# A change to a kernel

A Trainium2 kernel in Tile. Each change is traced through the code before it is run; then its result is given, and at the end why.

## The inputs

From the reference program:

~~~python
kernel_name = 'mk_conv_attn_hybrid_d2_conv_nchw96_f8f633'
~~~

The reference program's inputs, by name, type and shape:

~~~text
x: float32 [8, 96, 64, 64]
L0_conv_ln1_g: float32 [96]
L0_conv_ln1_b: float32 [96]
L0_conv_skip_scale: float32 [96]
L0_conv_ln2_g: float32 [96]
L0_conv_ln2_b: float32 [96]
L0_conv_skip_scale2: float32 [96]
L0_conv_in_proj_w: float32 [384, 96]
L0_conv_conv2d_w: float32 [192, 1, 3, 3]
L0_conv_conv2d_b: float32 [192]
L0_conv_x_proj_w: float32 [4, 38, 192]
L0_conv_dt_projs_w: float32 [4, 192, 6]
L0_conv_dt_projs_b: float32 [4, 192]
L0_conv_A_logs: float32 [768, 16]
L0_conv_Ds: float32 [768]
L0_conv_out_norm_g: float32 [192]
L0_conv_out_norm_b: float32 [192]
L0_conv_out_proj_w: float32 [96, 192]
L0_conv_cab_w1: float32 [32, 96, 3, 3]
L0_conv_cab_b1: float32 [32]
L0_conv_cab_w2: float32 [96, 32, 3, 3]
L0_conv_cab_b2: float32 [96]
L0_conv_ca_w1: float32 [3, 96, 1, 1]
L0_conv_ca_b1: float32 [3]
L0_conv_ca_w2: float32 [96, 3, 1, 1]
L0_conv_ca_b2: float32 [96]
L1_attn_Wqkv: float32 [96, 288]
L1_attn_bqkv: float32 [288]
L1_attn_Wff: float32 [96, 96]
L1_attn_bff: float32 [96]
L1_ffn_W1: float32 [384, 96]
L1_ffn_b1: float32 [384]
L1_ffn_W2: float32 [96, 384]
L1_ffn_b2: float32 [96]
~~~

## The kernel

This version passes the check below. Parts that the changes do not touch are left out, as marked.

~~~python
from contextlib import ExitStack
import numpy as np
import concourse.bass as bass
import concourse.tile as tile
from concourse import mybir
from concourse.masks import make_identity
F32 = mybir.dt.float32
F16 = mybir.dt.float16
BF16 = mybir.dt.bfloat16
F8 = mybir.dt.float8e5
AF = mybir.ActivationFunctionType
ALU = mybir.AluOpType
AX = mybir.AxisListType
PSUM = bass.MemoryType.PSUM
DRAM = bass.MemoryType.DRAM
B, C, H, W = 8, 96, 64, 64
L = H * W
NP = B // 2
DI = 192
NS = 16
K = 4
R = 6
G = 32
CH = 1024
NCH = L // CH
EPS = 1e-5
PR = 76
HD = 16
HID = 384
LN1G, LN1B, SKIP, LN2G, LN2B, SKIP2, CABB2, CAB2, BFF, B2 = range(10)
def phase_a(tc, a, xi_d, zs_d, inp_d, xd_d):
    nc = tc.nc
    with ExitStack() as ctx:
        cp = ctx.enter_context(tc.tile_pool(name="a_const", bufs=1))
        xp = ctx.enter_context(tc.tile_pool(name="a_x", bufs=2))
        sp = ctx.enter_context(tc.tile_pool(name="a_small", bufs=2))
        op = ctx.enter_context(tc.tile_pool(name="a_out", bufs=2))
        bp = ctx.enter_context(tc.tile_pool(name="a_big", bufs=1))
        ps = ctx.enter_context(tc.tile_pool(name="a_ps", bufs=6, space=PSUM))
        pst = ctx.enter_context(tc.tile_pool(name="a_pst", bufs=1, space=PSUM))
        ident = cp.tile([128, 128], F32, name="ident")
        make_identity(nc, ident)
        mean128 = cp.tile([128, 128], F32, name="mean128")
        nc.vector.memset(mean128, 1.0 / 128)
        vec = cp.tile([C, 10], F32, name="vec")
        nc.sync.dma_start(vec, a["vec96"])
        eps = cp.tile([128, 1], F32, name="eps")
        nc.vector.memset(eps, EPS)
        convb = cp.tile([128, 2], F32, name="convb")
        nc.sync.dma_start(convb, a["convb"])
        xwa = cp.tile([128, 2, PR], F32, name="xwa")
        nc.sync.dma_start(xwa, a["xwa"])
        xwb = cp.tile([64, 2, PR], F32, name="xwb")
        nc.sync.dma_start(xwb, a["xwb"])
        win = cp.tile([C, 2 * DI], F32, name="win")
        nc.sync.dma_start(win, a["winT"])
        wmain = cp.tile([C, 9, 128], F32, name="wmain")
        wmix = cp.tile([C, 9, 128], F32, name="wmix")
        nc.vector.memset(wmix, 0.0)
        with tc.tile_pool(name="a_cw", bufs=2) as cw:
            for t in range(9):
                tap = cw.tile([C, DI], F32, name="tap")
# ... lines 63 to 69 left out
        for i in range(2):
            pad = cp.tile([C, H + 2, W + 2], F32, name=f"pad{i}")
            nc.gpsimd.memset(pad, 0.0)
            pads.append(pad)
        for b in range(B):
            p, half = divmod(b, 2)
            xt = xp.tile([128, G, C], F32, name="xt")
            nc.sync.dma_start(xt, a["x"][b].rearrange("(g p c) -> p g c", p=128, c=C))
            st = sp.tile([128, G, 6], F32, name="st")
            tmv = sp.tile([128, G, 2], F32, name="tmv")
# ... lines 80 to 84 left out
            gps = pst.tile([128, 2, G], F32, name="gps")
            nc.tensor.matmul(gps[:, 0, :], mean128, tm, start=True, stop=True)
            gm = sp.tile([128, G], F32, name="gm")
            nc.vector.tensor_copy(gm, gps[:, 0, :])
            q = sp.tile([128, G], F32, name="q")
# ... lines 90 to 93 left out
            r = sp.tile([128, G], F32, name="r")
            nc.scalar.activation(r, gps[:, 1, :], AF.Sqrt, bias=eps)
            nc.vector.reciprocal(r, r)
            s = sp.tile([128, G], F32, name="s")
# ... lines 98 to 101 left out
            nc.vector.tensor_mul(s, s, r)
            def wide(v):
                return v.unsqueeze(2).to_broadcast([128, G, C])
            xn = xp.tile([128, G, C], F32, name="xn")
# ... lines 106 to 110 left out
            for j in range(8):
                tp = ps.tile([128, 512], F32, name="ps")
# ... lines 113 to 123 left out
                ti = ps.tile([128, 512], F32, name="ps")
# ... lines 125 to 128 left out
                if j % 4 == 0:
                    inp = op.tile([C, 2048], F32, name="inp")
# ... lines 131 to 134 left out
            xis = bp.tile([128, L], F32, name="xis")
            mix = bp.tile([128, L], F32, name="mix")
            xiw = bp.tile([128, L], F32, name="xiw")
            mixw = bp.tile([64, L], F32, name="mixw")
            def flipped(t, at):
                return t.rearrange("p (w h) -> p h w", h=H)[:, at.start // W : at.stop // W, :]
            for j in range(8):
                if j % 4 == 0:
                    zss = op.tile([128, 2048], F32, name="zss")
                at = slice(j * 512, j * 512 + 512)
                for w, dst, bias in ((wmain, xis, 0), (wmix, mix, 1)):
                    pc = ps.tile([128, 512], F32, name="ps")
                    for t in range(9):
                        dy, dx = divmod(t, 3)
                        nc.tensor.matmul(
                            pc.rearrange("p (h w) -> p h w", w=W),
                            w[:, t, :],
# ... lines 152 to 154 left out
                        )
                    nc.scalar.activation(dst[:, at], pc, AF.Silu, bias=convb[:, bias : bias + 1])
                pz = ps.tile([128, 512], F32, name="ps")
                nc.tensor.matmul(
                    pz.rearrange("p (h w) -> p h w", w=W),
                    win[:, DI : DI + 128],
                    pad[:, 8 * j + 1 : 8 * j + 9, 1 : W + 1],
                    start=True,
                    stop=True,
                )
                nc.scalar.activation(zss[:, (j % 4) * 512 : (j % 4) * 512 + 512], pz, AF.Silu)
                if j % 4 == 3:
                    cols = slice((j - 3) * 512, (j + 1) * 512)
                    nc.gpsimd.tensor_copy(
                        flipped(xiw, cols), xis[:, cols].rearrange("p (h w) -> p h w", w=W)
                    )
                    nc.gpsimd.tensor_copy(
                        flipped(mixw, cols), mix[0:64, cols].rearrange("p (h w) -> p h w", w=W)
                    )
                    nc.sync.dma_start(xi_d[0][p][half][:, cols], xis[:, cols])
                    nc.sync.dma_start(xi_d[0][p][2][rows, cols], mix[0:64, cols])
                    nc.sync.dma_start(zs_d[p][half][:, cols], zss)
                    nc.sync.dma_start(zs_d[p][2][rows, cols], mix[64:128, cols])
            nc.sync.dma_start(xi_d[1][p][half], xiw)
            nc.sync.dma_start(xi_d[1][p][2][rows, :], mixw)
            for o, main, rest in ((0, xis, mix), (1, xiw, mixw)):
                for j in range(8):
                    if j % 2 == 0:
                        xd = op.tile([PR, 1024], F32, name="xd")
                    at = slice(j * 512, j * 512 + 512)
                    px = ps.tile([128, 512], F32, name="ps")
                    nc.tensor.matmul(px[0:PR, :], xwa[:, o, :], main[:, at], start=True, stop=False)
                    nc.tensor.matmul(
                        px[0:PR, :], xwb[:, o, :], rest[0:64, at], start=False, stop=True
                    )
                    nc.vector.tensor_copy(xd[:, (j % 2) * 512 : (j % 2) * 512 + 512], px[0:PR, :])
                    if j % 2 == 1:
                        nc.sync.dma_start(xd_d[o][b][:, (j - 1) * 512 : (j + 1) * 512], xd)
def phase_s(tc, a, xi_d, xd_d, dl_d, du_d):
    nc = tc.nc
    with ExitStack() as ctx:
        cp = ctx.enter_context(tc.tile_pool(name="s_const", bufs=1))
        wp = ctx.enter_context(tc.tile_pool(name="s_w", bufs=3))
        ps = ctx.enter_context(tc.tile_pool(name="s_ps", bufs=4, space=PSUM))
        dtw = cp.tile([2 * R, K, 3, 128], F32, name="dtw")
        nc.sync.dma_start(dtw, a["dtw"])
        dtb = cp.tile([128, K, 3], F32, name="dtb")
        nc.sync.dma_start(dtb, a["dtb"])
        for p in range(NP):
            for o in range(2):
                for c in range(NCH):
                    at = slice(c * CH, c * CH + CH)
                    xs = []
                    for T in range(3):
                        t = wp.tile([128, CH], F32, name=f"xs{T}")
                        nc.sync.dma_start(t, xi_d[o][p][T][:, at])
                        xs.append(t)
                    for i in range(2):
                        k = o + 2 * i
                        st = wp.tile([2 * R, CH], F32, name="st")
                        r0 = 64 + R * i
                        for b in range(2):
                            nc.sync.dma_start(
                                st[R * b : R * b + R, :], xd_d[o][2 * p + b][r0 : r0 + R, at]
                            )
                        for T in range(3):
                            pd = ps.tile([128, CH], F32, name="ps")
                            for h in range(CH // 512):
                                hs = slice(h * 512, h * 512 + 512)
                                nc.tensor.matmul(
                                    pd[:, hs], dtw[:, k, T, :], st[:, hs], start=True, stop=True
                                )
                            dl = wp.tile([128, CH], F32, name="dl")
                            nc.scalar.activation(
                                dl, pd, AF.Softplus, bias=dtb[:, k, T : T + 1]
                            )
                            nc.sync.dma_start(dl_d[k][p][T][:, at], dl)
                            du = wp.tile([128, CH], F32, name="du")
                            nc.vector.tensor_mul(du, dl, xs[T])
                            part = wp.tile([128, 3, CH], BF16, name="part")
                            nc.scalar.copy(part[:, 0, :], du)
                            nc.vector.tensor_sub(du, du, part[:, 0, :])
                            nc.scalar.copy(part[:, 1, :], du)
                            nc.gpsimd.tensor_sub(part[:, 2, :], du, part[:, 1, :])
                            for s in range(3):
                                nc.sync.dma_start(
                                    du_d[k][p][T][:, 32 * s : 32 * s + 32, at], part[:, s, :]
                                )
class InOrder:
    def __init__(self, tc):
        self.tc, self.last = tc, None
    def matmul(self, *args, **kw):
        traced = self.tc.nc.cur_bb.bb.instructions
        n = len(traced)
        self.tc.nc.tensor.matmul(*args, **kw)
        for i in traced[n:]:
            if i.engine == mybir.EngineType.PE:
                if self.last is not None:
                    self.tc.add_manual_dep(
                        i,
                        self.last.name,
                        mybir.DependencyInfo(
                            mybir.DependencyClass.NoSync, mybir.DependencyReason.DATA
                        ),
                        reason="order",
                    )
                self.last = i
def phase_b(tc, a, xi_d, xd_d, dl_d, du_d, y_d):
    nc = tc.nc
    with ExitStack() as ctx:
        cp = ctx.enter_context(tc.tile_pool(name="b_const", bufs=1))
        bcp = ctx.enter_context(tc.tile_pool(name="b_bc", bufs=4))
        sp = ctx.enter_context(tc.tile_pool(name="b_s", bufs=8))
        wp = ctx.enter_context(tc.tile_pool(name="b_w", bufs=3))
        hcp = ctx.enter_context(tc.tile_pool(name="b_hc", bufs=8))
        ps = ctx.enter_context(tc.tile_pool(name="b_ps", bufs=3, space=PSUM))
        psy = ctx.enter_context(tc.tile_pool(name="b_psy", bufs=1, space=PSUM))
        sel = cp.tile([96, 4, 128], BF16, name="sel")
        with tc.tile_pool(name="b_tmp", bufs=1) as tp:
            self32 = tp.tile([96, 4, 128], F32, name="self32")
            nc.sync.dma_start(self32, a["sel"])
            nc.vector.tensor_copy(sel, self32)
        add = cp.tile([128, 4, 32], F32, name="add")
        nc.sync.dma_start(add, a["add"])
        am = cp.tile([128, K * 3 * 16], F32, name="am")
        nc.sync.dma_start(am, a["alog"])
        nc.scalar.activation(am, am, AF.Exp)
        nc.vector.tensor_scalar_mul(am, am, -1.0)
        dsk = cp.tile([128, K, 3], F32, name="dsk")
        nc.sync.dma_start(dsk, a["ds"])
        dsum = cp.tile([128, 3], F32, name="dsum")
        nc.vector.tensor_add(dsum, dsk[:, 0, :], dsk[:, 1, :])
        nc.vector.tensor_add(dsum, dsum, dsk[:, 2, :])
        nc.vector.tensor_add(dsum, dsum, dsk[:, 3, :])
        ys = [cp.tile([128, L], F32, name=f"y{T}") for T in range(3)]
        pe = InOrder(tc)
        halves = [slice(h * 512, h * 512 + 512) for h in range(CH // 512)]
        jobs = [
            (p, k, ci, T) for p in range(NP) for k in (1, 3, 0, 2)
            for ci in range(NCH) for T in range(3)
        ]
        units = [(job, q, j) for job in range(len(jobs)) for q in range(4) for j in range(4)]
        chunk, carries, bcs, S, pbs, hcs, yps = {}, {}, {}, {}, {}, {}, {}
        def where(job):
            p, k, ci, T = jobs[job]
            c = NCH - 1 - ci if k >= 2 else ci
            return p, k, ci, c, T, slice(c * CH, c * CH + CH)
        def load(job):
            p, k, ci, c, T, at = where(job)
            if T == 0:
                if ci == 0:
                    carries[p, k] = wp.tile([128, 3, 16], F32, name="carry", bufs=2)
                for b in range(2):
                    t = bcp.tile([128, 2, CH], F32, name="bc")
                    for i in range(2):
                        r0 = 32 * (k // 2) + 16 * i
                        nc.sync.dma_start(
                            t[:, i, :],
                            xd_d[k % 2][2 * p + b][r0 : r0 + 16, at]
                            .unsqueeze(1)
                            .to_broadcast([16, 8, CH]),
                        )
                    bcs[job // 3, b] = t
            for j in range(4):
                S[job, j] = sp.tile([96, CH], BF16, name="S")
                nc.sync.dma_start(S[job, j], du_d[k][p][T][j, :, at])
        def spread(u):
            job, q, j = units[u]
            if q == 0 and j == 0:
                load(job)
            pbs[u] = ps.tile([128, CH], F32, name="pb")
            for hs in halves:
                pe.matmul(pbs[u][:, hs], sel[:, q, :], S[job, j][:, hs], start=True, stop=True)
        def scan(u):
            job, q, j = units[u]
            p, k, ci, c, T, at = where(job)
            g = 4 * j + q
            step, last = (-1, 0) if k >= 2 else (1, CH - 1)
            m = bcs[job // 3, j // 2 if T == 2 else T]
            carry = carries[p, k][:, T, g : g + 1]
            dl = wp.tile([128, CH], F32, name="dl", bufs=4)
            nc.sync.dma_start(
                dl,
                dl_d[k][p][T][8 * g : 8 * g + 8, at].unsqueeze(0).to_broadcast([16, 8, CH]),
            )
            ai = (k * 3 + T) * 16 + g
            da = wp.tile([128, CH], F32, name="da")
            nc.scalar.activation(da, dl, AF.Exp, scale=am[:, ai : ai + 1])
            pb = pbs.pop(u)
            nc.vector.tensor_mul(pb, pb, m[:, 0, :])
            hh = wp.tile([128, CH], F32, name="hh")
            nc.vector.tensor_tensor_scan(
                hh[:, ::step], da[:, ::step], pb[:, ::step],
                0.0 if ci == 0 else carry, ALU.mult, ALU.add,
            )
            if ci < NCH - 1:
                nc.scalar.copy(carry, hh[:, last : last + 1])
            hc = hcp.tile([128, CH], F32, name="hc")
            nc.gpsimd.tensor_mul(hc, hh, m[:, 1, :])
            hcs[u] = hc
        def total(u):
            job, q, j = units[u]
            if q == 0:
                yps[job] = psy.tile([128, CH], F32, name="yp")
            for hs in halves:
                for i in range(4):
                    pe.matmul(
                        yps[job][32 * i : 32 * i + 32, hs], add[:, q, :],
                        hcs[u - 3 + i][:, hs],
                        start=(q == 0), stop=(q == 3),
                    )
            for i in range(4):
                hcs.pop(u - 3 + i)
            if q == 3:
                merge(job)
        def merge(job):
            p, k, ci, c, T, at = where(job)
            y, yp = ys[T], yps.pop(job)
            if k % 2:
                m = CH // H
                yv = y.rearrange("p (h w) -> p w h", w=W)[:, c * m : c * m + m, :]
                pv = yp.rearrange("p (w h) -> p w h", h=H)
                if k == 1:
                    nc.vector.tensor_copy(yv, pv)
                else:
                    nc.vector.tensor_add(yv, pv, yv)
                return
            if k == 0:
                xs = wp.tile([128, CH], F32, name="xs", bufs=2)
                nc.sync.dma_start(xs, xi_d[0][p][T][:, at])
                nc.vector.scalar_tensor_tensor(
                    y[:, at], xs, dsum[:, T : T + 1], y[:, at], ALU.mult, ALU.add
                )
            nc.vector.tensor_add(y[:, at], yp, y[:, at])
            if k == 2:
                nc.sync.dma_start(y_d[p][T][:, at], y[:, at])
        ahead = 3
        for u in range(ahead):
            spread(u)
        for u in range(len(units)):
            scan(u)
            if u + ahead < len(units):
                spread(u + ahead)
            if u % 4 == 0 and u > 0:
                total(u - 1)
        total(len(units) - 1)
def phase_c(tc, a, y_d, zs_d, inp_d, x1_d):
    nc = tc.nc
    with ExitStack() as ctx:
        cp = ctx.enter_context(tc.tile_pool(name="c_const", bufs=1))
        lp = ctx.enter_context(tc.tile_pool(name="c_load", bufs=3))
        wp = ctx.enter_context(tc.tile_pool(name="c_work", bufs=3))
        ps = ctx.enter_context(tc.tile_pool(name="c_ps", bufs=4, space=PSUM))
        lo, hi, whole = slice(0, 64), slice(64, 128), slice(0, 128)
        def ones(name, *blocks):
            t = cp.tile([128, 128], F32, name=name)
            nc.vector.memset(t, 0.0)
            for rows, columns in blocks:
                nc.vector.memset(t[rows, columns], 1.0)
            return t
        full = ones("full", (whole, whole))
        adds = {
# ... lines 417 to 424 left out
        eps = cp.tile([128, 1], F32, name="eps")
        nc.vector.memset(eps, EPS)
        vec = cp.tile([C, 10], F32, name="vec")
        nc.sync.dma_start(vec, a["vec96"])
        on = cp.tile([128, 2, 3], F32, name="on")
        nc.sync.dma_start(on, a["on"])
        wo = cp.tile([128, 3, C], F32, name="wo")
        nc.sync.dma_start(wo, a["woT"])
        for p in range(NP):
            for j in range(NCH):
                sl = slice(j * CH, j * CH + CH)
                yt, zt = [], []
                for T in range(3):
                    t = lp.tile([128, CH], F32, name=f"yt{T}")
                    nc.sync.dma_start(t, y_d[p][T][:, sl])
                    yt.append(t)
                    t = lp.tile([128, CH], F32, name=f"zt{T}")
                    nc.sync.dma_start(t, zs_d[p][T][:, sl])
                    zt.append(t)
                def sums(v, T):
                    t = ps.tile([128, CH], F32, name="ps")
                    for h in range(CH // 512):
                        hs = slice(h * 512, h * 512 + 512)
                        src = [q for q in range(3) if (T, q) in adds]
                        for q in src:
                            nc.tensor.matmul(
                                t[:, hs],
                                adds[T, q],
                                v[q][:, hs],
                                start=(q == src[0]),
                                stop=(q == src[-1]),
                            )
                    return t
                for T, t in enumerate([sums(yt, T) for T in range(3)]):
                    nc.vector.scalar_tensor_tensor(
# ... lines 460 to 462 left out
                for T in range(3):
                    t = wp.tile([128, CH], F32, name=f"sq{T}", bufs=2)
                    nc.scalar.activation(t, yt[T], AF.Square)
                    sq.append(t)
                for T in range(3):
                    v = sums(sq, T)
                    rs = wp.tile([128, CH], F32, name="rs")
# ... lines 470 to 480 left out
                for b in range(2):
                    inp = lp.tile([C, CH], F32, name="inp")
                    nc.sync.dma_start(inp, inp_d[2 * p + b][:, sl])
                    po = ps.tile([128, CH], F32, name="ps")
# ... lines 485 to 496 left out
def phase_d(tc, a, x1_d, out):
    nc = tc.nc
    with ExitStack() as ctx:
        cp = ctx.enter_context(tc.tile_pool(name="d_const", bufs=1))
        bp = ctx.enter_context(tc.tile_pool(name="d_big", bufs=2))
        b1p = ctx.enter_context(tc.tile_pool(name="d_big1", bufs=1))
        wp = ctx.enter_context(tc.tile_pool(name="d_work", bufs=2))
        ps = ctx.enter_context(tc.tile_pool(name="d_ps", bufs=3, space=PSUM))
        ps1 = ctx.enter_context(tc.tile_pool(name="d_ps1", bufs=1, space=PSUM))
        def load(name, shape):
            t = cp.tile(shape, F32, name=f"c_{name}")
            nc.sync.dma_start(t, a[name])
            return t
        ones = cp.tile([C, C], F32, name="ones")
        nc.vector.memset(ones, 1.0)
        eps = cp.tile([C, 1], F32, name="eps")
# ... lines 513 to 522 left out
        w1q = cp.tile([C, HID], F8, name="w1q")
        w2q = cp.tile([128, 3, C], F8, name="w2q")
        b1q = cp.tile([128, 3], F8, name="b1q")
        b2q = cp.tile([C, 1], F8, name="b2q")
        b1f = cp.tile([128, 3], F32, name="b1f")
        b2f = cp.tile([C, 1], F32, name="b2f")
# ... lines 529 to 537 left out
        for i in range(2):
            t = cp.tile([C, H + 2, W + 2], F32, name=f"pad{i}")
            nc.gpsimd.memset(t, 0.0)
            pads.append(t)
            t = cp.tile([96, H + 2, W + 2], F32, name=f"gpad{i}")
            nc.gpsimd.memset(t, 0.0)
            gpads.append(t)
        def halves():
            return [slice(h * 512, h * 512 + 512) for h in range(CH // 512)]
        def normalized(v):
            t = ps.tile([128, CH], F32, name="ps")
            for hs in halves():
                nc.tensor.matmul(t[0:C, hs], ones, v[:, hs], start=True, stop=True)
            xc = wp.tile([C, CH], F32, name="xc")
            nc.vector.scalar_tensor_tensor(xc, t[0:C, :], -1.0 / C, v, ALU.mult, ALU.add)
            sq = wp.tile([C, CH], F32, name="sq")
            nc.scalar.activation(sq, xc, AF.Square)
            t = ps.tile([128, CH], F32, name="ps")
            for hs in halves():
                nc.tensor.matmul(t[0:C, hs], ones, sq[:, hs], start=True, stop=True)
            rs = wp.tile([C, CH], F32, name="rs")
# ... lines 559 to 561 left out
        for b in range(B):
            pad, gpad = pads[b % 2], gpads[b % 2]
            x1 = bp.tile([C, L], F32, name="x1")
# ... lines 565 to 576 left out
            def conv(w, src, taps, j):
                t = ps.tile([128, CH], F32, name="ps")
# ... lines 579 to 599 left out
            cb = b1p.tile([C, L], F32, name="cb")
            part = wp.tile([C, NCH], F32, name="part")
# ... lines 602 to 608 left out
            pooled = wp.tile([C, 1], F32, name="pooled")
            nc.vector.tensor_reduce(pooled, part, AX.X, ALU.add)
            pa = ps1.tile([128, 2], F32, name="pa")
            nc.tensor.matmul(pa[0:3, 0:1], ca1, pooled, start=True, stop=True)
            s1 = wp.tile([3, 1], F32, name="s1")
            nc.scalar.activation(s1, pa[0:3, 0:1], AF.Relu, bias=cab1, scale=1.0 / L)
            nc.tensor.matmul(pa[0:C, 1:2], ca2, s1, start=True, stop=True)
            s2 = wp.tile([C, 1], F32, name="s2")
            nc.scalar.activation(s2, pa[0:C, 1:2], AF.Sigmoid, bias=vec[:, CAB2 : CAB2 + 1])
            tn = b1p.tile([C + 1, L], F32, name="tn")
            nc.vector.memset(tn[C : C + 1, :], 1.0)
            vk = ps1.tile([128, C], F32, name="vk")
            for j in range(NCH):
                at = slice(j * CH, j * CH + CH)
                xin = wp.tile([C, CH], F32, name="xin")
# ... lines 624 to 631 left out
                for i in range(CH // 256):
                    pk = ps.tile([128, 2, 512], F32, name="ps")
                    kv = wp.tile([128, 2, 2 * C], F32, name="kv")
# ... lines 635 to 650 left out
            vkm = wp.tile([C, C], F32, name="vkm")
            nc.vector.tensor_mul(vkm, vk[0:C, :], hmask)
            pm = ps1.tile([128, C], F32, name="vk")
            nc.tensor.matmul(pm[0:C, :], vkm, wff, start=True, stop=True)
            mm = wp.tile([C, C], F32, name="mm")
            nc.vector.tensor_copy(mm, pm[0:C, :])
            for j in range(NCH):
                at = slice(j * CH, j * CH + CH)
                pq = ps.tile([128, CH], F32, name="ps")
                for h, hs in enumerate(halves()):
                    t0 = j * CH + h * 512
                    nc.tensor.matmul(
                        pq[0:C, hs], wqkv[:, 0:C], tn[:, t0 : t0 + 512], start=True, stop=True
                    )
                qt = wp.tile([C, CH], F32, name="qt")
                nc.scalar.copy(qt, pq[0:C, :])
                pt = ps.tile([128, CH], F32, name="ps")
                for hs in halves():
                    nc.tensor.matmul(pt[0:C, hs], mm, qt[:, hs], start=True, stop=True)
                t1 = x1[:, at]
                nc.vector.scalar_tensor_tensor(
                    t1, pt[0:C, :], vec[:, BFF : BFF + 1], t1, ALU.add, ALU.add
                )
                xc, rs = normalized(t1)
                x8 = wp.tile([C, CH], F8, name="x8")
                nc.vector.tensor_tensor(x8, xc, rs, ALU.mult, saturate=False)
                h8 = wp.tile([128, 3, CH], F8, name="h8")
                for i in range(3):
                    ph = ps.tile([128, CH], F32, name="ps")
                    for hs in halves():
                        nc.tensor.matmul(
                            ph[:, hs], w1q[:, i * 128 : i * 128 + 128], x8[:, hs],
                            start=True, stop=True,
                        )
                    h16 = wp.tile([128, CH], F16, name="h16")
                    nc.scalar.copy(h16, ph)
                    nc.vector.tensor_scalar(
                        h16, h16, b1f[:, i : i + 1], 0.0, ALU.add, ALU.max
                    )
                    nc.vector.tensor_copy(h8[:, i, :], h16, saturate=False)
                po = ps.tile([128, CH], F32, name="ps")
                for hs in halves():
                    for i in range(3):
                        nc.tensor.matmul(
                            po[0:C, hs], w2q[:, i, :], h8[:, i, hs],
                            start=(i == 0), stop=(i == 2),
                        )
                o16 = wp.tile([C, CH], F16, name="o16")
                nc.scalar.copy(o16, po[0:C, :])
                nc.vector.tensor_scalar(o16, o16, b2f, None, ALU.add)
                nc.gpsimd.tensor_add(t1, t1, o16)
            nc.sync.dma_start(out[b], x1)
def block(tc, a, out):
    with tc.tile_pool(name="dram", bufs=1, space=DRAM) as dp:
        def pairs(name):
            return [
                [dp.tile([128, L], F32, name=f"{name}{p}_{T}") for T in range(3)]
                for p in range(NP)
            ]
        zs_d, y_d = pairs("zs"), pairs("y")
        xi_d = [pairs(f"xi{o}") for o in range(2)]
        dl_d = [pairs(f"dl{k}") for k in range(K)]
        du_d = [
            [
                [dp.tile([4, 96, L], BF16, name=f"du{k}_{p}_{T}") for T in range(3)]
                for p in range(NP)
            ]
            for k in range(K)
        ]
        xd_d = [[dp.tile([PR, L], F32, name=f"xd{o}_{b}") for b in range(B)] for o in range(2)]
        inp_d = [dp.tile([C, L], F32, name=f"inp{b}") for b in range(B)]
        x1_d = [dp.tile([C, L], F32, name=f"x1_{b}") for b in range(B)]
        phase_a(tc, a, xi_d, zs_d, inp_d, xd_d)
        phase_s(tc, a, xi_d, xd_d, dl_d, du_d)
        phase_b(tc, a, xi_d, xd_d, dl_d, du_d, y_d)
        phase_c(tc, a, y_d, zs_d, inp_d, x1_d)
        phase_d(tc, a, x1_d, out)
def layouts(i):
    i = {n: np.asarray(v) for n, v in i.items()}
    l0 = {n[8:]: v for n, v in i.items() if n.startswith("L0_conv_")}
    f = np.float32
    def tiles(v):
        m = np.concatenate([v[..., 128:], v[..., 128:]], -1)
        return np.moveaxis(np.stack([v[..., :128], v[..., :128], m], -1), -2, 0)
    xpw = l0["x_proj_w"]
    xw = np.zeros((DI, 2, PR), f)
    dtw = np.zeros((2 * R, K, 3, 128), f)
    parts = (
        (0, slice(0, 128), 0, slice(0, 128)),
        (1, slice(0, 128), 1, slice(0, 128)),
        (2, slice(0, 64), 0, slice(128, 192)),
        (2, slice(64, 128), 1, slice(128, 192)),
    )
    for k in range(K):
        i0, o = divmod(k, 2)
        xw[:, o, 32 * i0 : 32 * i0 + 32] = xpw[k, R:].T
        xw[:, o, 64 + R * i0 : 64 + R * i0 + R] = xpw[k, :R].T
        for T, rows, b, ch in parts:
            dtw[R * b : R * b + R, k, T, rows] = l0["dt_projs_w"][k, ch, :].T
    sel = np.zeros((3, 4, 8, 4, NS, 8), f)
    add = np.zeros((NS, 8, 4, 4, 8), f)
    for q in range(4):
        for d in range(8):
            sel[:, q, d, q, :, d] = 1
            add[:, d, q, q, d] = 1
    alog = tiles(np.moveaxis(l0["A_logs"].reshape(K, DI, NS), 2, 1))
    alog = alog.reshape(16, 8, K, NS, 3).transpose(3, 1, 2, 4, 0)
# ... lines 758 to 771 left out
    out = {
# ... lines 773 to 778 left out
        "xwb": xw[128:],
        "dtw": dtw,
        "sel": sel.reshape(96, 4, 128),
        "add": add.reshape(128, 4, 32),
        "dtb": tiles(l0["dt_projs_b"]),
        "alog": alog.reshape(128, -1),
        "ds": tiles(l0["Ds"].reshape(K, DI)),
        "on": tiles(np.stack([l0["out_norm_g"], l0["out_norm_b"]])),
        "woT": woT,
        "cabw1": np.tile(l0["cab_w1"].transpose(1, 2, 3, 0).reshape(C, 9, 32), (1, 1, 3)),
        "cabw2": l0["cab_w2"].transpose(2, 1, 3, 0).reshape(96, 3, C),
        "cabb1": np.tile(l0["cab_b1"].reshape(32, 1), (3, 1)),
# ... lines 791 to 801 left out
def kernel(**inputs):
# ... lines 803 to 806 left out
    for name, v in layouts(inputs).items():
        arrays[f"in_{name}"] = v
        args[name] = nc.dram_tensor(
            f"in_{name}", v.shape, mybir.dt.from_np(v.dtype), kind="ExternalInput"
        ).ap()
    out = nc.dram_tensor("out", (B, C, L), F32, kind="ExternalOutput").ap()
# ... lines 813 to 817 left out
~~~

## The check

Each version is built for the chip and then run in the instruction-level simulator with its race detector on. The run must end, and the outputs must be finite and agree with the reference within bounds. A version can fail by a data race, a semaphore race, a deadlock, NaN or inf, wrong values, a read of memory that it has not written, or a refusal by the build. The simulator fills memory that was never written with NaN and refuses most reads of bytes that still belong to an earlier tile. Tile gives a tile its slot at its first write; tiles of one tag take their slots in the order in which the code first writes them, while other ready work may be reordered; a deadlock over slots is found when the kernel is built.

## Change 1, to the kernel above

~~~diff
--- before.py
+++ after.py
@@ -190,56 +190,6 @@
                     nc.vector.tensor_copy(xd[:, (j % 2) * 512 : (j % 2) * 512 + 512], px[0:PR, :])
                     if j % 2 == 1:
                         nc.sync.dma_start(xd_d[o][b][:, (j - 1) * 512 : (j + 1) * 512], xd)
-def phase_s(tc, a, xi_d, xd_d, dl_d, du_d):
-    nc = tc.nc
-    with ExitStack() as ctx:
-        cp = ctx.enter_context(tc.tile_pool(name="s_const", bufs=1))
-        wp = ctx.enter_context(tc.tile_pool(name="s_w", bufs=3))
-        ps = ctx.enter_context(tc.tile_pool(name="s_ps", bufs=4, space=PSUM))
-        dtw = cp.tile([2 * R, K, 3, 128], F32, name="dtw")
-        nc.sync.dma_start(dtw, a["dtw"])
-        dtb = cp.tile([128, K, 3], F32, name="dtb")
-        nc.sync.dma_start(dtb, a["dtb"])
-        for p in range(NP):
-            for o in range(2):
-                for c in range(NCH):
-                    at = slice(c * CH, c * CH + CH)
-                    xs = []
-                    for T in range(3):
-                        t = wp.tile([128, CH], F32, name=f"xs{T}")
-                        nc.sync.dma_start(t, xi_d[o][p][T][:, at])
-                        xs.append(t)
-                    for i in range(2):
-                        k = o + 2 * i
-                        st = wp.tile([2 * R, CH], F32, name="st")
-                        r0 = 64 + R * i
-                        for b in range(2):
-                            nc.sync.dma_start(
-                                st[R * b : R * b + R, :], xd_d[o][2 * p + b][r0 : r0 + R, at]
-                            )
-                        for T in range(3):
-                            pd = ps.tile([128, CH], F32, name="ps")
-                            for h in range(CH // 512):
-                                hs = slice(h * 512, h * 512 + 512)
-                                nc.tensor.matmul(
-                                    pd[:, hs], dtw[:, k, T, :], st[:, hs], start=True, stop=True
-                                )
-                            dl = wp.tile([128, CH], F32, name="dl")
-                            nc.scalar.activation(
-                                dl, pd, AF.Softplus, bias=dtb[:, k, T : T + 1]
-                            )
-                            nc.sync.dma_start(dl_d[k][p][T][:, at], dl)
-                            du = wp.tile([128, CH], F32, name="du")
-                            nc.vector.tensor_mul(du, dl, xs[T])
-                            part = wp.tile([128, 3, CH], BF16, name="part")
-                            nc.scalar.copy(part[:, 0, :], du)
-                            nc.vector.tensor_sub(du, du, part[:, 0, :])
-                            nc.scalar.copy(part[:, 1, :], du)
-                            nc.gpsimd.tensor_sub(part[:, 2, :], du, part[:, 1, :])
-                            for s in range(3):
-                                nc.sync.dma_start(
-                                    du_d[k][p][T][:, 32 * s : 32 * s + 32, at], part[:, s, :]
-                                )
 class InOrder:
     def __init__(self, tc):
         self.tc, self.last = tc, None
@@ -259,16 +209,19 @@
                         reason="order",
                     )
                 self.last = i
-def phase_b(tc, a, xi_d, xd_d, dl_d, du_d, y_d):
+def phase_b(tc, a, xi_d, xd_d, dl_d, du_d, ya_d, ys_d, y_d):
     nc = tc.nc
     with ExitStack() as ctx:
         cp = ctx.enter_context(tc.tile_pool(name="b_const", bufs=1))
         bcp = ctx.enter_context(tc.tile_pool(name="b_bc", bufs=4))
-        sp = ctx.enter_context(tc.tile_pool(name="b_s", bufs=8))
+        sp = ctx.enter_context(tc.tile_pool(name="b_s", bufs=4))
         wp = ctx.enter_context(tc.tile_pool(name="b_w", bufs=3))
         hcp = ctx.enter_context(tc.tile_pool(name="b_hc", bufs=8))
+        yp_ = ctx.enter_context(tc.tile_pool(name="b_y", bufs=3))
+        gp = ctx.enter_context(tc.tile_pool(name="b_bg", bufs=2))
         ps = ctx.enter_context(tc.tile_pool(name="b_ps", bufs=3, space=PSUM))
         psy = ctx.enter_context(tc.tile_pool(name="b_psy", bufs=1, space=PSUM))
+        psg = ctx.enter_context(tc.tile_pool(name="b_psg", bufs=1, space=PSUM))
         sel = cp.tile([96, 4, 128], BF16, name="sel")
         with tc.tile_pool(name="b_tmp", bufs=1) as tp:
             self32 = tp.tile([96, 4, 128], F32, name="self32")
@@ -286,22 +239,86 @@
         nc.vector.tensor_add(dsum, dsk[:, 0, :], dsk[:, 1, :])
         nc.vector.tensor_add(dsum, dsum, dsk[:, 2, :])
         nc.vector.tensor_add(dsum, dsum, dsk[:, 3, :])
-        ys = [cp.tile([128, L], F32, name=f"y{T}") for T in range(3)]
+        dtw = cp.tile([2 * R, K, 3, 128], F32, name="dtw")
+        nc.sync.dma_start(dtw, a["dtw"])
+        dtb = cp.tile([128, K, 3], F32, name="dtb")
+        nc.sync.dma_start(dtb, a["dtb"])
+        yps = psy.tile([128, 2, 256], F32, name="yp")
         pe = InOrder(tc)
         halves = [slice(h * 512, h * 512 + 512) for h in range(CH // 512)]
         jobs = [
             (p, k, ci, T) for p in range(NP) for k in (1, 3, 0, 2)
             for ci in range(NCH) for T in range(3)
         ]
-        units = [(job, q, j) for job in range(len(jobs)) for q in range(4) for j in range(4)]
-        chunk, carries, bcs, S, pbs, hcs, yps = {}, {}, {}, {}, {}, {}, {}
+        units = [(job, j, q) for job in range(len(jobs)) for j in range(4) for q in range(4)]
+        carries, bcs, S, dls, sts, pbs, hcs = {}, {}, {}, {}, {}, {}, {}
         def where(job):
             p, k, ci, T = jobs[job]
             c = NCH - 1 - ci if k >= 2 else ci
             return p, k, ci, c, T, slice(c * CH, c * CH + CH)
-        def load(job):
+        def steps(job):
             p, k, ci, c, T, at = where(job)
             if T == 0:
+                sts[job // 3] = gp.tile([2 * R, CH], F32, name="st", bufs=1)
+                r0 = 64 + R * (k // 2)
+                for b in range(2):
+                    nc.sync.dma_start(
+                        sts[job // 3][R * b : R * b + R, :],
+                        xd_d[k % 2][2 * p + b][r0 : r0 + R, at],
+                    )
+            xs = gp.tile([128, CH], F32, name="xs")
+            nc.sync.dma_start(xs, xi_d[k % 2][p][T][:, at])
+            yield
+            dl = gp.tile([128, CH], F32, name="dls")
+            for hs in halves:
+                pd = psg.tile([128, 512], F32, name="pg")
+                pe.matmul(
+                    pd, dtw[:, k, T, :], sts[job // 3][:, hs], start=True, stop=True
+                )
+                nc.scalar.activation(dl[:, hs], pd, AF.Softplus, bias=dtb[:, k, T : T + 1])
+                yield
+            du = gp.tile([128, CH], F32, name="du", bufs=1)
+            nc.gpsimd.tensor_mul(du, dl, xs)
+            nc.sync.dma_start(dl_d[k][p][T][:, at], dl)
+            yield
+            part = gp.tile([128, 3, CH], BF16, name="part", bufs=1)
+            nc.scalar.copy(part[:, 0, :], du)
+            yield
+            nc.gpsimd.tensor_sub(du, du, part[:, 0, :])
+            yield
+            nc.scalar.copy(part[:, 1, :], du)
+            yield
+            nc.gpsimd.tensor_sub(part[:, 2, :], du, part[:, 1, :])
+            yield
+            for s in range(3):
+                nc.sync.dma_start(du_d[k][p][T][:, 32 * s : 32 * s + 32, at], part[:, s, :])
+            yield
+        def join(p):
+            for T in range(3):
+                yc = gp.tile([128, L], F32, name="yc", bufs=1)
+                nc.sync.dma_start(yc, ys_d[1][p][T])
+                ycv = yc.rearrange("p (w h) -> p h w", h=H)
+                for c in range(NCH):
+                    at = slice(c * CH, c * CH + CH)
+                    rows = slice(c * CH // W, (c + 1) * CH // W)
+                    xs = gp.tile([128, CH], F32, name="jx")
+                    nc.sync.dma_start(xs, xi_d[0][p][T][:, at])
+                    yr = gp.tile([128, CH], F32, name="jy")
+                    nc.sync.dma_start(yr, ys_d[0][p][T][:, at])
+                    yield
+                    nc.scalar.mul(xs, xs, dsum[:, T : T + 1])
+                    yield
+                    nc.gpsimd.tensor_add(yr, yr, xs)
+                    yield
+                    yv = yr.rearrange("p (h w) -> p h w", w=W)
+                    nc.gpsimd.tensor_add(yv, yv, ycv[:, rows, :])
+                    yield
+                    nc.sync.dma_start(y_d[p][T][:, at], yr)
+                    yield
+        def fetch(u):
+            job, j, q = units[u]
+            p, k, ci, c, T, at = where(job)
+            if j == 0 and q == 0 and T == 0:
                 if ci == 0:
                     carries[p, k] = wp.tile([128, 3, 16], F32, name="carry", bufs=2)
                 for b in range(2):
@@ -315,33 +332,34 @@
                             .to_broadcast([16, 8, CH]),
                         )
                     bcs[job // 3, b] = t
-            for j in range(4):
+            if q == 0:
                 S[job, j] = sp.tile([96, CH], BF16, name="S")
                 nc.sync.dma_start(S[job, j], du_d[k][p][T][j, :, at])
+            g = 4 * j + q
+            dls[u] = wp.tile([128, CH], F32, name="dl", bufs=5)
+            nc.sync.dma_start(
+                dls[u],
+                dl_d[k][p][T][8 * g : 8 * g + 8, at].unsqueeze(0).to_broadcast([16, 8, CH]),
+            )
+        def weight(u):
+            job, j, q = units[u]
+            return bcs[job // 3, j // 2 if job % 3 == 2 else job % 3]
         def spread(u):
-            job, q, j = units[u]
-            if q == 0 and j == 0:
-                load(job)
+            job, j, q = units[u]
             pbs[u] = ps.tile([128, CH], F32, name="pb")
             for hs in halves:
                 pe.matmul(pbs[u][:, hs], sel[:, q, :], S[job, j][:, hs], start=True, stop=True)
         def scan(u):
-            job, q, j = units[u]
+            job, j, q = units[u]
             p, k, ci, c, T, at = where(job)
             g = 4 * j + q
             step, last = (-1, 0) if k >= 2 else (1, CH - 1)
-            m = bcs[job // 3, j // 2 if T == 2 else T]
             carry = carries[p, k][:, T, g : g + 1]
-            dl = wp.tile([128, CH], F32, name="dl", bufs=4)
-            nc.sync.dma_start(
-                dl,
-                dl_d[k][p][T][8 * g : 8 * g + 8, at].unsqueeze(0).to_broadcast([16, 8, CH]),
-            )
             ai = (k * 3 + T) * 16 + g
             da = wp.tile([128, CH], F32, name="da")
-            nc.scalar.activation(da, dl, AF.Exp, scale=am[:, ai : ai + 1])
+            nc.scalar.activation(da, dls.pop(u), AF.Exp, scale=am[:, ai : ai + 1])
             pb = pbs.pop(u)
-            nc.vector.tensor_mul(pb, pb, m[:, 0, :])
+            nc.vector.tensor_mul(pb, pb, weight(u)[:, 0, :])
             hh = wp.tile([128, CH], F32, name="hh")
             nc.vector.tensor_tensor_scan(
                 hh[:, ::step], da[:, ::step], pb[:, ::step],
@@ -350,54 +368,80 @@
             if ci < NCH - 1:
                 nc.scalar.copy(carry, hh[:, last : last + 1])
             hc = hcp.tile([128, CH], F32, name="hc")
-            nc.gpsimd.tensor_mul(hc, hh, m[:, 1, :])
+            nc.gpsimd.tensor_mul(hc, hh, weight(u)[:, 1, :])
             hcs[u] = hc
         def total(u):
-            job, q, j = units[u]
-            if q == 0:
-                yps[job] = psy.tile([128, CH], F32, name="yp")
-            for hs in halves:
+            job, j, q = units[u]
+            p, k, ci, c, T, at = where(job)
+            yp = yps[:, j % 2, :]
+            for n in range(4):
                 for i in range(4):
                     pe.matmul(
-                        yps[job][32 * i : 32 * i + 32, hs], add[:, q, :],
-                        hcs[u - 3 + i][:, hs],
-                        start=(q == 0), stop=(q == 3),
-                    )
+                        yp[32 * i : 32 * i + 32, :], add[:, n, :],
+                        hcs[u - 3 + n][:, 256 * i : 256 * i + 256],
+                        start=(n == 0), stop=(n == 3),
+                    )
+            for n in range(4):
+                hcs.pop(u - 3 + n)
+            y = yp_.tile([128, 256], F32, name="y")
+            o = k % 2
+            if k < 2:
+                nc.scalar.copy(y, yp)
+                nc.sync.dma_start(ya_d[o][p][T][c, j], y)
+                return
+            prev = yp_.tile([128, 256], F32, name="prev")
+            nc.sync.dma_start(prev, ya_d[o][p][T][c, j])
+            nc.vector.tensor_add(y, yp, prev)
             for i in range(4):
-                hcs.pop(u - 3 + i)
-            if q == 3:
-                merge(job)
-        def merge(job):
-            p, k, ci, c, T, at = where(job)
-            y, yp = ys[T], yps.pop(job)
-            if k % 2:
-                m = CH // H
-                yv = y.rearrange("p (h w) -> p w h", w=W)[:, c * m : c * m + m, :]
-                pv = yp.rearrange("p (w h) -> p w h", h=H)
-                if k == 1:
-                    nc.vector.tensor_copy(yv, pv)
-                else:
-                    nc.vector.tensor_add(yv, pv, yv)
-                return
-            if k == 0:
-                xs = wp.tile([128, CH], F32, name="xs", bufs=2)
-                nc.sync.dma_start(xs, xi_d[0][p][T][:, at])
-                nc.vector.scalar_tensor_tensor(
-                    y[:, at], xs, dsum[:, T : T + 1], y[:, at], ALU.mult, ALU.add
+                nc.sync.dma_start(
+                    ys_d[o][p][T][
+                        32 * j : 32 * j + 32, c * CH + 256 * i : c * CH + 256 * i + 256
+                    ],
+                    y[32 * i : 32 * i + 32, :],
                 )
-            nc.vector.tensor_add(y[:, at], yp, y[:, at])
-            if k == 2:
-                nc.sync.dma_start(y_d[p][T][:, at], y[:, at])
-        ahead = 3
+        def beside():
+            for job in range(2, len(jobs)):
+                yield 0, job - 1, steps(job)
+                p, k, ci, T = jobs[job]
+                if p > 0 and k == 1 and ci == 1 and T == 0:
+                    yield job, len(jobs), join(p - 1)
+        todo = [g for g in beside()]
+        for job in range(2):
+            for _ in steps(job):
+                pass
+        ahead, early = 3, 4
+        def finish(before):
+            for g in [g for g in todo if g[1] < before]:
+                for _ in g[2]:
+                    pass
+                todo.remove(g)
+        for u in range(early):
+            fetch(u)
         for u in range(ahead):
             spread(u)
         for u in range(len(units)):
+            if u + early < len(units):
+                if (u + early) % 16 == 0:
+                    finish((u + early) // 16)
+                fetch(u + early)
             scan(u)
             if u + ahead < len(units):
                 spread(u + ahead)
             if u % 4 == 0 and u > 0:
                 total(u - 1)
+            else:
+                while todo:
+                    for g in todo:
+                        if g[0] <= u // 16 and (g[1] <= u // 16 + 1 or g[1] == len(jobs)):
+                            break
+                    else:
+                        break
+                    if next(g[2], g) is not g:
+                        break
+                    todo.remove(g)
         total(len(units) - 1)
+        for _ in join(NP - 1):
+            pass
 def phase_c(tc, a, y_d, zs_d, inp_d, x1_d):
     nc = tc.nc
     with ExitStack() as ctx:
@@ -708,6 +752,14 @@
                 for p in range(NP)
             ]
         zs_d, y_d = pairs("zs"), pairs("y")
+        ys_d = [pairs(f"ys{o}") for o in range(2)]
+        ya_d = [
+            [
+                [dp.tile([NCH, 4, 128, 256], F32, name=f"ya{o}_{p}_{T}") for T in range(3)]
+                for p in range(NP)
+            ]
+            for o in range(2)
+        ]
         xi_d = [pairs(f"xi{o}") for o in range(2)]
         dl_d = [pairs(f"dl{k}") for k in range(K)]
         du_d = [
@@ -721,8 +773,7 @@
         inp_d = [dp.tile([C, L], F32, name=f"inp{b}") for b in range(B)]
         x1_d = [dp.tile([C, L], F32, name=f"x1_{b}") for b in range(B)]
         phase_a(tc, a, xi_d, zs_d, inp_d, xd_d)
-        phase_s(tc, a, xi_d, xd_d, dl_d, du_d)
-        phase_b(tc, a, xi_d, xd_d, dl_d, du_d, y_d)
+        phase_b(tc, a, xi_d, xd_d, dl_d, du_d, ya_d, ys_d, y_d)
         phase_c(tc, a, y_d, zs_d, inp_d, x1_d)
         phase_d(tc, a, x1_d, out)
 def layouts(i):
~~~

### Trace

1. The hunks, in order.
- Hunk 1 removes `phase_s`, its pools and its writes of `dl_d` and `du_d`.
- Hunk 2 adds `ya_d` and `ys_d` to the signature, lowers `b_s` from 8 to 4, and adds SBUF pools `b_y` (3) and `b_bg` (2) and a PSUM pool `b_psg` (1). `b_ps` stays at `bufs=3`.
- Hunk 3 drops the `ys` tiles, loads `dtw` and `dtb`, makes one `yps` of `[128, 2, 256]`, and reorders units to `(job, j, q)`. It adds the generators `steps` (tags `st`, `xs`, `dls`, `pg`, `du`, `part`) and `join` (tags `yc`, `jx`, `jy`), and turns `load` into `fetch`.
- Hunk 4 loads `S` at `q == 0`, moves the `dl` load into `fetch` with `bufs=5`, and adds `weight`.
- Hunk 5 rewrites `total` to accumulate over `n` into `yps[:, j % 2, :]`, stores through `ya_d` and `ys_d`, removes `merge`, and adds the interleaving loop.
- Hunks 6 and 7 add the DRAM tiles `ys_d` and `ya_d` and remove the call of `phase_s`.

2. PSUM banks. Does the new pool fit? The Trainium skill, page "PSUM — Partial Sum Buffer", gives 8 banks of 2 KiB per partition.
- `pb` is `[128, 1024]` fp32, 4096 bytes, 2 banks. Three slots take 6 banks.
- Before the change `yp` was 4096 bytes, 2 banks, so the total was 8.
- After it `yps` is 2 × 256 × 4 = 2048 bytes, 1 bank, and `pg` is 512 × 4 = 2048 bytes, 1 bank.
- The total is 6 + 1 + 1 = 8 banks, which fits exactly.

3. SBUF in `phase_b`, per partition, in KiB. All pools but `b_tmp` enter the same `ExitStack`, so they are open together. Does the sum fit?
- `b_bc`: `bc` is 2 × 1024 × 4 = 8, times 4 slots gives 32.
- `b_s`: `S` is 1024 × 2 bytes = 2, times 4 gives 8.
- `b_w`: `dl` 4 × 5 = 20, `da` 4 × 3 = 12, `hh` 4 × 3 = 12, and `carry` 192 bytes × 2 = 0.4. The sum is 44.4.
- `b_hc`: 4 × 8 = 32.
- `b_y`: `y` 1 × 3 and `prev` 1 × 3 give 6.
- `b_bg`: `st` 4 × 1, `xs` 4 × 2 = 8, `dls` 8, `du` 4, `part` 3 × 1024 × 2 bytes = 6, `yc` 16, `jx` 8, `jy` 8. The sum is 62.
- `b_const`: `sel` 1, `add` 0.5, `am` 0.75, `dtw` 4 × 3 × 128 × 4 bytes = 6, and the small tiles under 0.2. The sum is about 8.4.
- `b_tmp`: 2, for a short time.

The total is 32 + 8 + 44.4 + 32 + 6 + 62 + 8.4 + 2 = about 195. The Trainium skill, page "SBUF — State Buffer", gives about 208 KiB usable. The margin is 13 KiB, and space does not stop the build.

4. Accumulation in `total`. Both halves of `yps` lie in one bank. For `n = 0`, four matmuls with `start=True` write quadrants `i = 0..3`. The PSUM page states that such a matmul clears the written-bits, not the data, over the bank on the quadrants it writes, so the four groups are independent. Then `n = 1..3` add. `pe.matmul` chains the matmuls in traced order, so the group for `j + 1` starts after the group for `j` has issued its last matmul. The other half keeps its data. Its reader, `nc.scalar.copy(y, yp)` or `tensor_add(y, yp, prev)`, shares the bank with the next group, and Tile serializes same-bank pairs of two engines within one tile. All these matmuls contract over 128 partitions, so no two row tiles meet. The `tensor_add` has one PSUM input.

5. Indices. With `u % 4 == 0`, `total(u - 1)` has `q = 3`, and `hcs[u - 3 + n]` holds `g = 4j + n`. `add[:, n, :]` sums 16 states into row `8n + d` of 32. Partition `32i + 8n + d` is channel `32j + 8n + d`, columns `256i` onward. The store writes `ys_d` rows `32j..32j+32` at `c * CH + 256 * i`, which agrees. `ya_d[o][p][T][c, j]` is written by `k = 1` and `k = 0` and read by `k = 3` and `k = 2`, indexed by the true chunk `c`. The order `(1, 3, 0, 2)` puts each writer first. In `join`, `ys_d[1]` is in `(w h)` order, `ycv` views it as `h w`, and `rows` is 16 rows per chunk. The sum of `ys_d[0]`, `dsum * xs` and `ycv` matches the old `merge`. In `steps`, `o = k % 2` and `r0 = 64 + R * (k // 2)` match `k = o + 2 * i`.

6. Is `steps(job)` traced before `fetch` reads `dl_d` and `du_d`? Jobs 0 and 1 are drained up front. The entry for job J is `(0, J - 1, ...)`.
- It may advance when `J - 1 <= u // 16 + 1`, so `steps(2)` runs from `u = 0`.
- Per 16 units there are 12 trips (13 in job 0) that reach the loop with `next`.
- `steps` has 9 yields: 1 + 2 + 1 + 4 + 1. The tenth call ends it, and all stores precede the ninth yield.
- So `steps(J)` completes during job J − 2, and its first fetch comes at `u = 16J − 4`, in job J − 1.
- `finish(J)` at that same `u` drains every entry with `J' − 1 < J` before `fetch`, which closes the question even when other work takes the calls.

7. The joins. `join(p - 1)` is gated by job `48p + 3` and sits after `steps(48p + 3)` in `todo`.
- The last store of pair `p − 1` is traced at `u = 16 · 48p`, before the gate, so its reads follow their writers.
- Once open, the join stands ahead of `steps(48p + 6)` and takes every call. It has 3 × 4 × 5 = 60 yields, about 5 jobs, and `finish` covers the steps meanwhile.
- The last join in `todo` opens at job 147 and ends near job 152 of 192. `join(3)` runs after the loop.
- `y_d` is therefore fully written for `phase_c`.

8. Slots. Does any first write wait on a reader traced later?
- `dl`: `fetch(u + 4)` precedes `scan(u)`, so `dls[u..u+4]` are live, 5 tiles in 5 slots.
- `bc`: two tiles per job triple. The next two load 4 units early, 4 in 4 slots.
- `S`: `fetch` of a new `j` at `u + 4` while `spread` is at `u + 3`, so at most 2 are live.
- `pb`: `spread(u + 3)` follows `scan(u)`, which holds the last reader.
- `hc`: 5 are live at most, in 8 slots.
- `carry`: 2 slots cover the early allocation.
- `st`, `du`, `part` and `pg` have one slot each. The steps generators run one after another, since `todo` is scanned in order and `finish` drains in order, so each previous reader is traced earlier. The same holds for `yc` across `T`.

Every slot is released by instructions traced before the next first write.

9. Engines and operands. GpSimd's `tensor_mul(du, dl, xs)`, `tensor_sub` and `tensor_add` touch SBUF only. Tile tracks the dependencies between them and the ScalarE copies of `part`. The Softplus reads `pg` on ScalarE with `bias` of `[128, 1]`, and `nc.scalar.mul` takes a `[128, 1]` column of `dsum`. No DMA casts, as `part` and `du_d` are both bf16. The new store shapes agree: `[128, 256]` into `ya_d[c, j]` and `[32, 256]` into `ys_d`. The removed phase held no manual waits. Parts of `layouts`, `kernel` and `phase_c` are left out and are not touched by the diff.

10. Weighing. PSUM is exactly full at 8 banks, SBUF is near 195 KiB, and the slot counts for `dl` and `bc` are exact but sufficient. The riskiest new access is the read of `dl_d` and `du_d` in `fetch`, now interleaved with their producers, and `finish((u + early) // 16)` closes it. Next comes the shared bank of `yps`, closed by the ordered `pe.matmul` chain and per-quadrant `start=(n == 0)`. The forecast is a pass, with a build refusal or a slot deadlock from reordering as the remaining risks.

Verdict before the run: it passes the check (chance of passing: 66 in 100).

### Result

The version passed the check. It also gave the right result on a Trainium2 chip.

## Why change 1 passed

A near version produced NaN or inf:

~~~text
NonfiniteError: ys10_0_93 has 524288 nan elements, 100%
~~~

From that version to this one:

~~~diff
--- before.py
+++ after.py
@@ -402,8 +402,8 @@
         def beside():
             for job in range(2, len(jobs)):
-                yield job - 1, steps(job)
+                yield 0, job - 1, steps(job)
                 p, k, ci, T = jobs[job]
                 if p > 0 and k == 1 and ci == 1 and T == 0:
-                    yield len(jobs), join(p - 1)
+                    yield job, len(jobs), join(p - 1)
         todo = [g for g in beside()]
         for job in range(2):
@@ -412,6 +412,6 @@
         ahead, early = 3, 4
         def finish(before):
-            for g in [g for g in todo if g[0] < before]:
-                for _ in g[1]:
+            for g in [g for g in todo if g[1] < before]:
+                for _ in g[2]:
                     pass
                 todo.remove(g)
@@ -433,9 +433,9 @@
                 while todo:
                     for g in todo:
-                        if g[0] <= u // 16 + 1 or g[0] == len(jobs):
+                        if g[0] <= u // 16 and (g[1] <= u // 16 + 1 or g[1] == len(jobs)):
                             break
                     else:
                         break
-                    if next(g[1], g) is not g:
+                    if next(g[2], g) is not g:
                         break
                     todo.remove(g)
~~~

The weakest place is the order in which the background generators are traced. Tile derives dependencies from traced access history, so a DRAM read traced before its writer waits on nothing. `join(p - 1)` must therefore start after `total` has traced the last `ys_d` stores of pair `p - 1`. The gate `g[0] <= u // 16`, fed by `yield job, len(jobs), join(p - 1)`, opens it at job `48p + 3`, while the last store comes at `u = 16 · 48p`. This rule comes from the code.

The near version tested only `g[0] <= u // 16 + 1 or g[0] == len(jobs)`, so a join was eligible from `u = 0`. In job 0, `steps(2)` ends on its tenth call, `steps(3)` is not yet eligible, and the scan of `todo` falls through to `join(0)`. Its first act is `nc.sync.dma_start(yc, ys_d[1][p][T])` with `p = 0`, `T = 0`. `pairs("ys1")` names that tile `ys10_0`, and 128 × 4096 = 524288 elements matches "524288 nan elements, 100%": the whole tile was unwritten, since `k = 3` first stores there at job 12. On a chip the early join would likely read stale HBM (not run).

The trace in hindsight. Step 7 decided it: "gated by job `48p + 3`", with the last store of pair `p − 1` at `u = 16 · 48p`, is the gate the near version lacked. Step 7 is loose by one: `steps(48p + 5)` becomes eligible in job `48p + 3` together with the join and stands behind it in `todo`, so it, not `steps(48p + 6)`, is the first entry left to `finish`. The passed check settles the doubts left in step 10: the 8 PSUM banks and about 195 KiB of SBUF built, the exact slot counts for `dl` and `bc` gave no deadlock, and the shared `yps` bank gave right values. No step rested on left-out lines.

To carry over. When a phase is turned into generators interleaved with another loop under Tile, find for each generator the earliest trip at which the selection loop can pick it, including fall-through past ineligible entries, and check that every DRAM tile it reads has its writers traced before that trip.
